# A change to a kernel

A Trainium2 kernel in raw Bass. Each change is traced through the code before it is run; then its result is given, and at the end why.

## The inputs

From the reference program:

~~~python
kernel_name = 'mk_adaln_ffn_d2_seqx_r8_d4e09d'
~~~

The reference program's inputs, by name, type and shape:

~~~text
x: float32 [4, 256, 256]
cond_2048: float32 [4, 256]
L0_cond_W_ih: float32 [256, 768]
L0_cond_W_hh: float32 [256, 768]
L0_cond_b_ih: float32 [768]
L0_cond_b_hh: float32 [768]
L0_ffn_router_w: float32 [256, 8]
L0_ffn_gate_up_w: float32 [8, 256, 256]
L0_ffn_down_w: float32 [8, 128, 256]
L0_ffn_shared_gate_w: float32 [256, 128]
L0_ffn_shared_up_w: float32 [256, 128]
L0_ffn_shared_down_w: float32 [128, 256]
L1_cond_b: float32 [256]
L1_ffn_router_w: float32 [8, 256]
L1_ffn_down_w: float32 [8, 16, 256]
L1_ffn_up_w: float32 [8, 256, 16]
~~~

## The kernel

This version passes the check below. Parts that the changes do not touch are left out, as marked.

~~~python
from contextlib import ExitStack
import concourse.bass as bass
from concourse import mybir
F32 = mybir.dt.float32
ALU = mybir.AluOpType
ACT = mybir.ActivationFunctionType
AX = mybir.AxisListType
P = 128
B = 4
D = 256
T = 256
HALVES = D // P
STEPS = P // B
CHUNKS = T // STEPS
G3 = 3 * D
HB = HALVES * B
QUADS = 4
QF = P // QUADS
E0, I0 = 8, 128
E1, I1 = 8, 16
UNITS = E0 + 1
TAPS = 4
CARRY = (TAPS - 1) * B
def build(nc, x_c, small_d, bias_d, w_ih_d, w_hh_d, r0_d, gu_d, dn_d, sg_d, su_d, sd_d, r1_d, d1_d, u1_d, out_c):
    with ExitStack() as ctx:
        def sb(name, shape, dt=F32):
            return ctx.enter_context(nc.sbuf_tensor(name, shape, dt))
        def bank(name, shape):
            return ctx.enter_context(nc.psum_tensor(name, shape, F32))
        def sem(name):
            return ctx.enter_context(nc.semaphore(name))
        w_ih = sb("w_ih", [P, HALVES, G3])
        w_hh = sb("w_hh", [P, HALVES, G3])
# ... lines 34 to 36 left out
        proj1 = sb("proj1", [P, HALVES, E1 * I1 + E1])
        up1 = sb("up1", [P, D])
        ident = sb("ident", [P, P])
        ones = sb("ones", [P, HALVES, P])
        bias_rows = sb("bias_rows", [1, 2, G3])
        rz_bias = sb("rz_bias", [1, 2 * D])
        neg_b_in = sb("neg_b_in", [P, HALVES])
        neg_b_hn = sb("neg_b_hn", [P, HALVES, B])
        small = sb("small", [P, HALVES, B + 3])
        cond = small[:, :, 0:B]
        b_in, b_hn, conv_b = (small[:, :, B + i] for i in range(3))
        table_warm = sb("table_warm", [P, 1])
        before = sb("before", [P, E0, E0])
        hid = [sb(f"hid{i}", [P, 3 * HB + 2]) for i in range(2)]
        turned_rh = sb("turned_rh", [P, 2 * HALVES * QF])
        turned_z = sb("turned_z", [P, HALVES * QF])
        cand_mul = sb("cand_mul", [P, 3 * HB])
        cand_out = sb("cand_out", [P, 3 * HB])
        upd_mul = sb("upd_mul", [P, 3 * HB])
        cand_in = sb("cand_in", [P, STEPS, 3 * HB])
        gi_rz = sb("gi_rz", [P, 2 * D])
        hist = sb("hist", [P, HALVES, P])
        moe0_x = sb("moe0_x", [P, HALVES, P])
        x_pre = sb("x_pre", [P, HALVES, P])
        x_res = sb("x_res", [P, HALVES, P])
        x1 = sb("x1", [P, HALVES, CARRY + P])
        logits0 = sb("logits0", [P, E0])
        sig0 = sb("sig0", [P, E0])
# ... lines 65 to 80 left out
        gate1 = sb("gate1", [P, E1])
        sig_hx = sb("sig_hx", [P, E1 * I1])
        act1 = sb("act1", [P, E1 * I1])
        gated1 = sb("gated1", [P, E1 * I1])
        gated1_c = sb("gated1_c", [P, P])
        out_sb = sb("out_sb", [P, HALVES, P])
        ps_rh = bank("ps_rh", [P, 512])
        ps_z = bank("ps_z", [P, 512])
        ps_gi = bank("ps_gi", [P, 512])
        ps_gu = bank("ps_gu", [P, 512])
        ps_gu2 = bank("ps_gu2", [P, 512])
        ps_t = bank("ps_t", [P, 512])
        ps_moe0 = bank("ps_moe0", [P, 512])
        ps_moe1 = bank("ps_moe1", [P, 512])
        loaded_gru = sem("loaded_gru")
        loaded_in = sem("loaded_in")
        loaded_small = sem("loaded_small")
        loaded_moe = sem("loaded_moe")
        pool_const = sem("pool_const")
        cleared = sem("cleared")
        biases_ready = sem("biases_ready")
        masks_ready = sem("masks_ready")
        x_pre_loaded = sem("x_pre_loaded")
        x_res_loaded = sem("x_res_loaded")
        stored = sem("stored")
        h_ready = sem("h_ready")
        rh_summed = sem("rh_summed")
        z_summed = sem("z_summed")
        rh_turned = sem("rh_turned")
        z_turned = sem("z_turned")
        cand_parts = sem("cand_parts")
        arg_ready = sem("arg_ready")
        n_ready = sem("n_ready")
        hist_kept = sem("hist_kept")
        gi_used = sem("gi_used")
        gi_summed = sem("gi_summed")
        gi_ready = sem("gi_ready")
        in_summed = sem("in_summed")
        in_ready = sem("in_ready")
        moe0_x_ready = sem("moe0_x_ready")
        logits0_summed = sem("logits0_summed")
# ... lines 122 to 142 left out
        gated1_c_ready = sem("gated1_c_ready")
        moe1_summed = sem("moe1_summed")
        out_ready = sem("out_ready")
        carried = sem("carried")
        WARM_UPS = 6
        SMALL_LOADS, MOE_LOADS = 2, 9
        CLEARS, BIASES, POOL_CONSTS = 8, 2 + B, 5
        CONV_OPS = HALVES * TAPS
        RANK_OPS = 4
        SOFT_OPS = 9
        def gate_cols(w, k, gate, quad):
            cols = w[:, k, gate * D:(gate + 1) * D] if k is not None else w[:, gate * D:(gate + 1) * D]
            return cols.rearrange("p (c q f) -> p c q f", c=HALVES, q=QUADS)[:, :, quad, :]
        def rh_cols(k, quad):
            return w_hh[:, k, :].rearrange("p (g c q f) -> p g c q f", c=HALVES, q=QUADS, f=QF)[:, 0:3:2, :, quad, :]
        def gate_out(ps, quad):
            return ps[QF * quad:QF * quad + B, 0:HALVES * QF].rearrange("p (c f) -> p c f", c=HALVES)
        def hid_cols(i, k=None):
            trip = hid[i % 2][:, 2:2 + 3 * HB].rearrange("p (c b three) -> p c b three", c=HALVES, b=B)
            return trip[:, :, :, 0] if k is None else trip[:, k, :, 0]
        def third(buf, i):
            return buf.rearrange("p (c b three) -> p c b three", c=HALVES, b=B)[:, :, :, i]
        def turned(buf, gate=0):
            cols = buf[:, gate * HALVES * QF:(gate + 1) * HALVES * QF]
            return cols.rearrange("p (c f) -> p c f", c=HALVES)[:, :, 0:B]
        def runs_after(n, least):
            return not isinstance(n, int) or n >= least
        FIRST_LOOP, LAST_LOOP = 2, CHUNKS - 2
        def iterations(eng, run):
            run(0, gru=True, pre=True, moe0=False, moe1=False)
            run(1, gru=True, pre=True, moe0=True, moe1=False)
            with eng.Fori(FIRST_LOOP, LAST_LOOP + 1) as c:
                run(c, gru=True, pre=True, moe0=True, moe1=True)
            run(CHUNKS - 1, gru=True, pre=False, moe0=True, moe1=True)
            run(CHUNKS, gru=False, pre=False, moe0=True, moe1=True)
            run(CHUNKS + 1, gru=False, pre=False, moe0=False, moe1=True)
        TAIL_STEPS = STEPS + 1
        def turn_at(gru):
            return 3 if gru else 4
        def down_at(gru):
            return 5 if gru else 8
        def gu_bank(u, gru):
            return ps_gu if gru or u % 2 == 0 else ps_gu2
        def unit_of(s, at):
            u, rest = divmod(s - at, 3)
            return u if rest == 0 and 0 <= u < UNITS else None
        block = ctx.enter_context(nc.Block())
        @block.sync
        def _(sp):
            sp.dma_start(small[:, :, :], small_d).then_inc(loaded_small, 16)
            sp.dma_start(bias_rows[:, :, :], bias_d).then_inc(loaded_small, 16)
            sp.dma_start(x_pre[:, :, :], x_c[0].rearrange("p (c t) -> p c t", c=HALVES)).then_inc(x_pre_loaded, 16)
            sp.dma_start(w_ih[:, :, :], w_ih_d).then_inc(loaded_in, 16)
            sp.dma_start(w_hh[:, :, :], w_hh_d).then_inc(loaded_gru, 16)
            sp.dma_start(gate_up[:, 1:UNITS, :, :], gu_d).then_inc(loaded_moe, 16)
            sp.dma_start(down[:, 1:UNITS, :], dn_d).then_inc(loaded_moe, 16)
            def run(c, gru, pre, moe0, moe1):
                if pre:
                    sp.wait_ge(in_summed, c + 1)
                    sp.dma_start(x_pre[:, :, :], x_c[c + 1].rearrange("p (c t) -> p c t", c=HALVES))\
                      .then_inc(x_pre_loaded, 16)
                if moe0:
                    if runs_after(c, 2):
                        sp.wait_ge(x1_ready, c - 1)
                    sp.dma_start(x_res[:, :, :], x_c[c - 1].rearrange("p (c t) -> p c t", c=HALVES))\
                      .then_inc(x_res_loaded, 16)
                if moe1:
                    sp.wait_ge(out_ready, c - 1)
                    sp.dma_start(out_c[c - 2].rearrange("p (c t) -> p c t", c=HALVES), out_sb[:, :, :])\
                      .then_inc(stored, 16)
            iterations(sp, run)
            sp.wait_ge(stored, 16 * CHUNKS)
        @block.gpsimd
        def _(pool):
            nc.gpsimd.memset(ident[:, :], 0.0).then_inc(pool_const, 1)
            nc.gpsimd.memset(before[:, :, :], 1.0).then_inc(pool_const, 1)
            nc.gpsimd.memset(ones[:, :, :], 1.0).then_inc(pool_const, 1)
            pool.wait_ge(pool_const, 3)
            nc.gpsimd.affine_select(out=ident[:, :], in_=ident[:, :], compare_op=ALU.not_equal, fill=1.0, base=0,
                                    pattern=[[-1, P]], channel_multiplier=1).then_inc(pool_const, 1)
            nc.gpsimd.affine_select(out=before[:, :, :], in_=before[:, :, :], compare_op=ALU.is_gt, fill=0.0, base=0,
                                    pattern=[[1, E0], [-1, E0]], channel_multiplier=0).then_inc(pool_const, 1)
            def run(c, gru, pre, moe0, moe1):
                if not gru:
                    return
                for s in range(STEPS):
                    pool.wait_ge(h_ready, STEPS * c + s + 2)
                    nc.gpsimd.tensor_tensor(hist[:, :, B * s:B * s + B], hid_cols(s + 1), ones[:, :, 0:B], ALU.mult)\
                      .then_inc(hist_kept, 1)
                if runs_after(c, 1):
                    pool.wait_ge(gu_summed, UNITS * c)
                pool.wait_ge(hist_kept, STEPS * (c + 1))
                nc.gpsimd.tensor_tensor(moe0_x[:, :, :], hist[:, :, :], ones[:, :, :], ALU.mult)\
                  .then_inc(moe0_x_ready, 1)
                pool.wait_ge(moe0_x_ready, c + 1)
            iterations(pool, run)
        @block.scalar
        def _(act):
            def copy_gi(q):
                act.wait_ge(gi_summed, q + 1)
                if runs_after(q, 1):
                    act.wait_ge(gi_used, q)
                nc.scalar.activation(gi_rz[:, :], ps_gi[:, :], ACT.Copy).then_inc(gi_ready, 1)
            def place_in(q):
                act.wait_ge(in_summed, q + 1)
                for half in range(HALVES):
                    dst = cand_in[:, :, :].rearrange("p s (c b three) -> p s c b three", c=HALVES, b=B)
                    nc.scalar.activation(
                        dst[:, :, half, :, 1],
                        ps_moe1[:, half * P:(half + 1) * P].rearrange("p (s b) -> p s b", b=B),
                        ACT.Identity, bias=neg_b_in[:, half:half + 1], scale=-1.0).then_inc(in_ready, 1)
            act.wait_ge(biases_ready, BIASES)
            act.wait_ge(cleared, CLEARS)
            nc.scalar.activation(table_warm[:, :], neg_b_in[:, 0:1], ACT.Sigmoid)
            copy_gi(0)
            place_in(0)
            act.dma_start(router0[:, :, :], r0_d).then_inc(loaded_moe, 16)
            act.dma_start(gate_up[:, 0, :, 0:I0], sg_d).then_inc(loaded_moe, 16)
            act.dma_start(gate_up[:, 0, :, I0:2 * I0], su_d).then_inc(loaded_moe, 16)
            act.dma_start(down[:, 0, :], sd_d).then_inc(loaded_moe, 16)
            act.dma_start(proj1[:, :, 0:E1 * I1], d1_d).then_inc(loaded_moe, 16)
            act.dma_start(proj1[:, :, E1 * I1:E1 * I1 + E1], r1_d).then_inc(loaded_moe, 16)
            act.dma_start(up1[:, :], u1_d).then_inc(loaded_moe, 16)
            def gru_step(c, s):
                n = STEPS * c + s
                act.wait_ge(rh_turned, n + 1)
                nc.scalar.activation(third(cand_mul[:, :], 1), turned(turned_rh), ACT.Sigmoid)\
                  .then_inc(cand_parts, 1)
                act.wait_ge(z_turned, n + 1)
                nc.scalar.activation(third(upd_mul[:, :], 2), turned(turned_z), ACT.Sigmoid)
                act.wait_ge(arg_ready, n + 1)
                trip_in = cand_out[:, :].rearrange("p (j three) -> p j three", three=3)[:, :, 1:3]
                trip_out = hid[s % 2][:, 2:2 + 3 * HB].rearrange("p (j three) -> p j three", three=3)[:, :, 1:3]
                nc.scalar.activation(trip_out, trip_in, ACT.Tanh).then_inc(n_ready, 1)
            def run(c, gru, pre, moe0, moe1):
                for s in range(STEPS if gru else TAIL_STEPS):
                    if gru:
                        gru_step(c, s)
                    if moe0:
                        q = c - 1
                        if s == 2:
                            act.wait_ge(logits0_ready, q + 1)
                            nc.scalar.activation(sig0[:, :], logits0[:, :], ACT.Sigmoid).then_inc(sig0_ready, 1)
                        u = unit_of(s, 1)
                        if u is not None:
                            n = UNITS * q + u
                            act.wait_ge(gu_summed, n + 1)
                            if u == 0:
                                if runs_after(q, 1):
                                    act.wait_ge(hidden0_ready, n)
                                nc.scalar.activation(sig_gate[:, :], gu_bank(u, gru)[:, 0:I0], ACT.Sigmoid)\
                                  .then_inc(sig_gate_ready, 1)
                            else:
                                act.wait_ge(hidden0_ready, n)
                                if u == 1:
                                    act.wait_ge(rank0_step, RANK_OPS * (q + 1))
                                nc.scalar.activation(sig_gate[:, :], gu_bank(u, gru)[:, 0:I0], ACT.Sigmoid,
                                                     scale=probs[:, u - 1:u]).then_inc(sig_gate_ready, 1)
                        u = unit_of(s, turn_at(gru))
                        if u is not None:
                            n = UNITS * q + u
                            act.wait_ge(hidden0_turned, n + 1)
                            if runs_after(n, 1):
                                act.wait_ge(down_summed, n)
                            nc.scalar.activation(hidden0_c[:, :], ps_t[:, 0:P], ACT.Copy).then_inc(hidden0_c_ready, 1)
                    if moe1:
                        q = c - 2
                        if s == 11:
                            act.wait_ge(top1_ready, 2 * (q + 1))
                            nc.scalar.activation(sig_up[:, :], hx1[:, E1 * I1:E1 * I1 + E1], ACT.Sigmoid,
                                                 bias=neg_top1[:, 0:1]).then_inc(exp_ready, 1)
                            nc.scalar.activation(sig_dn[:, :], hx1[:, E1 * I1:E1 * I1 + E1], ACT.Sigmoid,
                                                 bias=top1[:, 0:1], scale=-1.0).then_inc(exp_ready, 1)
                            nc.scalar.activation(sig_hx[:, :], hx1[:, 0:E1 * I1], ACT.Sigmoid).then_inc(sig_hx_ready, 1)
                        if s == 19:
                            act.wait_ge(gated1_turned, q + 1)
                            nc.scalar.activation(gated1_c[:, :], ps_moe1[:, D:D + P], ACT.Copy).then_inc(gated1_c_ready, 1)
                    if pre:
                        if s == STEPS - 2:
                            copy_gi(c + 1)
                        if s == STEPS - 1:
                            place_in(c + 1)
            iterations(act, run)
        @block.vector
        def _(dve):
            for part in (ps_rh[:, 0:2 * HALVES * QF], ps_z[:, 0:HALVES * QF], cand_mul[:, :], upd_mul[:, :],
                         cand_in[:, :, :], hid[0][:, :], hid[1][:, :], x1[:, :, 0:CARRY]):
                nc.vector.memset(part, 0.0).then_inc(cleared, 1)
            dve.wait_ge(loaded_small, 16 * SMALL_LOADS)
            nc.vector.tensor_scalar(neg_b_in[:, :], b_in[:, :], -1.0, None, ALU.mult).then_inc(biases_ready, 1)
            nc.vector.tensor_tensor(rz_bias[:, :], bias_rows[:, 0, 0:2 * D], bias_rows[:, 1, 0:2 * D], ALU.add)\
              .then_inc(biases_ready, 1)
            for b in range(B):
                nc.vector.tensor_scalar(neg_b_hn[:, :, b], b_hn[:, :], -1.0, None, ALU.mult).then_inc(biases_ready, 1)
            dve.wait_ge(cleared, CLEARS)
            nc.vector.memset(third(cand_mul[:, :], 2), -1.0).then_inc(masks_ready, 1)
            nc.vector.memset(third(upd_mul[:, :], 1), 1.0).then_inc(masks_ready, 1)
            nc.vector.tensor_copy(hid_cols(0), cond).then_inc(h_ready, 1)
            dve.wait_ge(biases_ready, BIASES)
            dve.wait_ge(masks_ready, 2)
            dve.wait_ge(pool_const, POOL_CONSTS)
            def turn_rh(n, s):
                dve.wait_ge(rh_summed, n + 1)
                nc.vector.transpose(turned_rh[:, :], ps_rh[:, 0:2 * HALVES * QF]).then_inc(rh_turned, 1)
                dve.wait_ge(rh_turned, n + 1)
                nc.vector.tensor_tensor(third(cand_in[:, s, :], 0), neg_b_hn[:, :, :], turned(turned_rh, 1),
                                        ALU.subtract).then_inc(cand_parts, 1)
            def candidate(c, n, s):
                dve.wait_ge(cand_parts, 2 * (n + 1))
                if s == 0:
                    dve.wait_ge(in_ready, HALVES * (c + 1))
                nc.vector.tensor_tensor_scan(cand_out[:, :], cand_mul[:, :], cand_in[:, s, :], 0.0, ALU.mult, ALU.add)\
                  .then_inc(arg_ready, 1)
            def turn_z(n):
                dve.wait_ge(z_summed, n + 1)
                nc.vector.transpose(turned_z[:, :], ps_z[:, 0:HALVES * QF]).then_inc(z_turned, 1)
            def update(n, s):
                dve.wait_ge(n_ready, n + 1)
                if runs_after(n, 2):
                    dve.wait_ge(hist_kept, n - 1)
                nc.vector.tensor_tensor_scan(hid[(s + 1) % 2][:, 0:3 * HB], upd_mul[:, :],
                                             hid[s % 2][:, 2:2 + 3 * HB], 0.0, ALU.mult, ALU.add).then_inc(h_ready, 1)
            def compare(values, which, op):
                at_j = values[:, None, :].to_broadcast([P, E0, E0])
                at_e = values[:, :, None].to_broadcast([P, E0, E0])
                return nc.vector.tensor_tensor(pairs[:, :, which, :], at_j, at_e, op)
            def unit_hidden(q, u, ps_gu):
                n = UNITS * q + u
                dve.wait_ge(sig_gate_ready, n + 1)
# ... lines 372 to 374 left out
                else:
                    nc.vector.scalar_tensor_tensor(act_gate[:, :], ps_gu[:, 0:I0], probs[:, u - 1:u], sig_gate[:, :],
                                                   ALU.mult, ALU.mult).then_inc(act_gate_ready, 1)
                dve.wait_ge(act_gate_ready, n + 1)
                if runs_after(n, 1):
# ... lines 380 to 383 left out
                else:
                    nc.vector.scalar_tensor_tensor(hidden0[:, :], ps_gu[:, I0:2 * I0], probs[:, u - 1:u],
                                                   act_gate[:, :], ALU.mult, ALU.mult).then_inc(hidden0_ready, 1)
            def moe0_part(q, s, gru):
                if s == 2:
                    dve.wait_ge(logits0_summed, q + 1)
                    nc.vector.tensor_copy(logits0[:, :], ps_t[:, 0:E0]).then_inc(logits0_ready, 1)
                if s == 3:
                    dve.wait_ge(logits0_ready, q + 1)
                    compare(logits0, 0, ALU.is_gt)
                    compare(logits0, 1, ALU.is_equal).then_inc(rank0_step, 1)
                    dve.wait_ge(rank0_step, RANK_OPS * q + 1)
                    nc.vector.tensor_tensor(pairs[:, :, 1, :], pairs[:, :, 1, :], before[:, :, :], ALU.mult)\
                      .then_inc(rank0_step, 1)
                if s == 4:
                    dve.wait_ge(rank0_step, RANK_OPS * q + 2)
                    nc.vector.tensor_reduce(rank[:, :], pairs[:, :, :, :], AX.XY, ALU.add).then_inc(rank0_step, 1)
                    dve.wait_ge(rank0_step, RANK_OPS * q + 3)
                    dve.wait_ge(sig0_ready, q + 1)
                    nc.vector.scalar_tensor_tensor(probs[:, :], rank[:, :], 1.5, sig0[:, :], ALU.is_lt, ALU.mult)\
                      .then_inc(rank0_step, 1)
                u = unit_of(s, 2)
                if u is not None:
                    unit_hidden(q, u, gu_bank(u, gru))
                if s == (STEPS - 2 if gru else TAIL_STEPS - 1):
                    dve.wait_ge(down_summed, UNITS * (q + 1))
                    dve.wait_ge(x_res_loaded, 16 * (q + 1))
                    if runs_after(q, 1):
                        dve.wait_ge(carried, q)
                    nc.vector.tensor_tensor(x1[:, :, CARRY:CARRY + P],
                                            ps_moe0[:, 0:D].rearrange("p (c t) -> p c t", c=HALVES), x_res[:, :, :],
                                            ALU.add).then_inc(x1_ready, 1)
            def conv(q, tap):
                for half in range(HALVES):
# ... lines 418 to 424 left out
                    else:
                        dve.wait_ge(conv_step, CONV_OPS * q + HALVES * (tap - 1) + half + 1)
                        nc.vector.scalar_tensor_tensor(y[:, half, :], src, w, y[:, half, :], ALU.mult, ALU.add)\
                          .then_inc(conv_step, 1)
            def soft_before(q, k):
                dve.wait_ge(soft_step, SOFT_OPS * q + k - 1)
            def moe1_part(q, s):
# ... lines 432 to 435 left out
                if s == 10:
                    dve.wait_ge(proj1_summed, q + 1)
                    nc.vector.tensor_copy(hx1[:, :], ps_moe1[:, 0:E1 * I1 + E1]).then_inc(hx1_ready, 1)
                    dve.wait_ge(hx1_ready, q + 1)
                    nc.vector.tensor_reduce(top1[:, :], hx1[:, E1 * I1:E1 * I1 + E1], AX.X, ALU.max)\
                      .then_inc(top1_ready, 1)
                    dve.wait_ge(top1_ready, 2 * q + 1)
                    nc.vector.tensor_scalar(neg_top1[:, :], top1[:, :], -1.0, None, ALU.mult).then_inc(top1_ready, 1)
                if s == 12:
                    dve.wait_ge(exp_ready, 2 * (q + 1))
                    nc.vector.reciprocal(sig_dn[:, :], sig_dn[:, :]).then_inc(soft_step, 1)
                    soft_before(q, 2)
                    nc.vector.tensor_tensor(expd[:, :], sig_up[:, :], sig_dn[:, :], ALU.mult).then_inc(soft_step, 1)
                    soft_before(q, 3)
                    nc.vector.tensor_reduce(total[:, :], expd[:, :], AX.X, ALU.add).then_inc(soft_step, 1)
                if s == 13:
                    soft_before(q, 4)
# ... lines 453 to 463 left out
                if s == 16:
                    soft_before(q, 8)
                    nc.vector.tensor_reduce(rank[:, :], pairs[:, :, :, :], AX.XY, ALU.add).then_inc(soft_step, 1)
                    soft_before(q, 9)
                    nc.vector.scalar_tensor_tensor(gate1[:, :], rank[:, :], 1.5, weights[:, :], ALU.is_lt, ALU.mult)\
# ... lines 469 to 479 left out
                if s == 24:
# ... lines 481 to 483 left out
                    nc.vector.tensor_tensor(out_sb[:, :, :], ps_moe1[:, 0:D].rearrange("p (c t) -> p c t", c=HALVES),
                                            x1[:, :, CARRY:CARRY + P], ALU.add).then_inc(out_ready, 1)
                if s == 25:
                    nc.vector.tensor_copy(x1[:, :, 0:CARRY], x1[:, :, P:P + CARRY]).then_inc(carried, 1)
            def run(c, gru, pre, moe0, moe1):
                for s in range(STEPS if gru else TAIL_STEPS):
                    if gru:
                        n = STEPS * c + s
                        turn_rh(n, s)
                        turn_z(n)
                        candidate(c, n, s)
                        update(n, s)
                    if moe0:
                        moe0_part(c - 1, s, gru)
                    if moe1:
                        moe1_part(c - 2, s)
            iterations(dve, run)
        @block.tensor
        def _(pe):
            def input_rz(q, s, ps, gate):
                for quad in range(QUADS):
                    last = nc.tensor.matmul(gate_out(ps, quad), ident[:, B * s:B * s + B],
                                            gate_cols(gi_rz, None, gate, quad), start=True, stop=False,
                                            skip_group_check=True)
                return last
            def input_parts(q, s):
                n = STEPS * q + s
                if s == 0:
                    pe.wait_ge(gi_ready, q + 1)
                if runs_after(n, 1):
                    pe.wait_ge(rh_turned, n)
                input_rz(q, s, ps_rh, 0)
                if runs_after(n, 1):
                    pe.wait_ge(z_turned, n)
                last = input_rz(q, s, ps_z, 1)
                if s == STEPS - 1:
                    last.then_inc(gi_used, 1)
            def gru_step(c, s):
                n = STEPS * c + s
                pe.wait_ge(h_ready, n + 1)
                for k in range(HALVES):
                    for quad in range(QUADS):
                        dst = ps_rh[QF * quad:QF * quad + B, 0:2 * HALVES * QF]
                        last = nc.tensor.matmul(dst.rearrange("p (g c f) -> p g c f", g=2, c=HALVES), hid_cols(s, k),
                                                rh_cols(k, quad), start=False, stop=(k == HALVES - 1),
                                                skip_group_check=True)
                last.then_inc(rh_summed, 1)
                for k in range(HALVES):
                    for quad in range(QUADS):
                        last = nc.tensor.matmul(gate_out(ps_z, quad), hid_cols(s, k), gate_cols(w_hh, k, 1, quad),
                                                start=False, stop=(k == HALVES - 1), skip_group_check=True)
                last.then_inc(z_summed, 1)
            COLS = 4
            PRE_PARTS = COLS + HALVES * COLS
            def pre_rz(q, j):
                if j == 0:
                    if runs_after(q, 1):
                        pe.wait_ge(gi_ready, q)
                k, col = j // COLS - 1, j % COLS
                dst = ps_gi[:, P * col:P * (col + 1)]
                if k < 0:
                    nc.tensor.matmul(dst, ones[0:1, 0, :], rz_bias[0:1, P * col:P * (col + 1)], start=(col == 0),
                                     stop=False, skip_group_check=True)
                    return
                if j == COLS:
                    pe.wait_ge(x_pre_loaded, 16 * (q + 1))
                last = nc.tensor.matmul(dst, x_pre[:, k, :], w_ih[:, k, P * col:P * (col + 1)], start=False,
                                        stop=(k == HALVES - 1), skip_group_check=True)
                if j == PRE_PARTS - 1:
                    last.then_inc(gi_summed, 1)
            def pre_in(q, j, moe1_done):
                half, k = j // HALVES, j % HALVES
                if j == 0:
                    if runs_after(q, 1):
                        pe.wait_ge(in_ready, HALVES * q)
                    if moe1_done is not None:
                        pe.wait_ge(out_ready, moe1_done)
                last = nc.tensor.matmul(ps_moe1[:, half * P:(half + 1) * P],
                                        w_ih[:, k, 2 * D + half * P:2 * D + (half + 1) * P], x_pre[:, k, :],
                                        start=(j == 0), stop=(k == HALVES - 1), skip_group_check=True)
                if j == 2 * HALVES - 1:
                    last.then_inc(in_summed, 1)
            def moe0_part(q, s, gru):
                u = unit_of(s, 0)
                if u is not None:
                    n = UNITS * q + u
                    if u == 0:
                        pe.wait_ge(moe0_x_ready, q + 1)
                    if gru and runs_after(n, 1):
                        pe.wait_ge(hidden0_ready, n)
                    elif not gru:
                        pe.wait_ge(hidden0_ready, n - 1)
                    nc.tensor.matmul(gu_bank(u, gru)[:, 0:2 * I0], moe0_x[:, 0, :], gate_up[:, u, 0, :], start=True, stop=False)
                u = unit_of(s, 1)
                if u is not None:
                    last = nc.tensor.matmul(gu_bank(u, gru)[:, 0:2 * I0], moe0_x[:, 1, :], gate_up[:, u, 1, :], start=False,
                                            stop=True)
                    last.then_inc(gu_summed, 1)
                if s == 2:
                    if runs_after(q, 1):
                        pe.wait_ge(hidden0_c_ready, UNITS * q)
                    for k in range(HALVES):
                        last = nc.tensor.matmul(ps_t[:, 0:E0], moe0_x[:, k, :], router0[:, k, :], start=(k == 0),
                                                stop=(k == HALVES - 1))
                    last.then_inc(logits0_summed, 1)
                u = unit_of(s, turn_at(gru))
                if u is not None:
                    n = UNITS * q + u
                    pe.wait_ge(hidden0_ready, n + 1)
                    if u == 0:
                        pe.wait_ge(logits0_ready, q + 1)
                    else:
                        pe.wait_ge(hidden0_c_ready, n)
                    nc.tensor.transpose(ps_t[:, 0:P], hidden0[:, :], ident[:, :]).then_inc(hidden0_turned, 1)
                u = unit_of(s, down_at(gru))
                if u is not None:
                    n = UNITS * q + u
                    pe.wait_ge(hidden0_c_ready, n + 1)
                    if u == 0 and runs_after(q, 1):
                        pe.wait_ge(x1_ready, q)
                    for half in range(HALVES):
                        last = nc.tensor.matmul(ps_moe0[:, half * P:(half + 1) * P],
                                                down[:, u, half * P:(half + 1) * P], hidden0_c[:, :],
                                                start=(u == 0 and half == 0), stop=(u == UNITS - 1),
                                                skip_group_check=True)
                    last.then_inc(down_summed, 1)
            def moe1_part(q, s):
                if s in (8, 10):
                    k = (8, 10).index(s)
                    if k == 0:
                        pe.wait_ge(conv_step, CONV_OPS * (q + 1))
                        placed = min(q + 3, CHUNKS) if isinstance(q, int) else q + 3
                        pe.wait_ge(in_ready, HALVES * placed)
                        if runs_after(q, 1):
                            pe.wait_ge(out_ready, q)
                    last = nc.tensor.matmul(ps_moe1[:, 0:E1 * I1 + E1], y[:, k, :], proj1[:, k, :], start=(k == 0),
                                            stop=(k == HALVES - 1))
                    if k == HALVES - 1:
                        last.then_inc(proj1_summed, 1)
                if s == 19:
                    pe.wait_ge(gated1_ready, q + 1)
                    pe.wait_ge(hx1_ready, q + 1)
                    nc.tensor.transpose(ps_moe1[:, D:D + P], gated1[:, :], ident[:, :]).then_inc(gated1_turned, 1)
                if s in (20, 22):
                    half = (20, 22).index(s)
# ... lines 629 to 632 left out
                    if half == HALVES - 1:
                        last.then_inc(moe1_summed, 1)
            RZ_AT = (1, 4, 5, 7, 11, 13, 14, 16, 17, 23, 25, 28)
            IN_AT = (26, 28, 28, 30)
            def pre_part(q, s, moe1_done):
                for j, at in enumerate(RZ_AT):
                    if at == s:
                        pre_rz(q, j)
                for j, at in enumerate(IN_AT):
                    if at == s:
                        pre_in(q, j, moe1_done)
            def keep_warm():
                nc.tensor.matmul(ps_gu2[:, 0:D], ident[:, :], ones[:, :, :], start=True, stop=True)
            def run(c, gru, pre, moe0, moe1):
                if isinstance(c, int) and c == 1:
                    pe.wait_ge(loaded_moe, 16 * MOE_LOADS)
                for s in range(STEPS if gru else TAIL_STEPS):
                    if gru:
                        gru_step(c, s)
                    if moe0:
                        moe0_part(c - 1, s, gru)
                    if moe1:
                        moe1_part(c - 2, s)
                    if pre:
                        pre_part(c + 1, s, c - 1 if moe1 else None)
                    if gru and not moe0:
                        keep_warm()
                    if gru and s < STEPS - 1:
                        input_parts(c, s + 1)
                    elif pre:
                        input_parts(c + 1, 0)
            pe.wait_ge(pool_const, POOL_CONSTS)
            for _ in range(WARM_UPS):
                keep_warm()
            pe.wait_ge(biases_ready, BIASES)
            pe.wait_ge(cleared, CLEARS)
            pe.wait_ge(loaded_in, 16)
            for j in range(PRE_PARTS):
# ... lines 671 to 676 left out
def kernel(x, cond_2048, L0_cond_W_ih, L0_cond_W_hh, L0_cond_b_ih, L0_cond_b_hh, L0_ffn_router_w, L0_ffn_gate_up_w,
# ... lines 678 to 682 left out
    def halves(w):
        w = np.asarray(w)
        return w.reshape((HALVES, P) + w.shape[1:]).swapaxes(0, 1)
# ... lines 686 to 705 left out
    args = [nc.dram_tensor(name, a.shape, mybir.dt.from_np(a.dtype), kind="ExternalInput").ap()
            for name, a in arrays.items()]
    out = nc.dram_tensor("out_c", (CHUNKS, P, D), F32, kind="ExternalOutput").ap()
# ... lines 709 to 712 left out
~~~

## The check

Each version is built for the chip and then run in the instruction-level simulator with its race detector on. The run must end, and the outputs must be finite and agree with the reference within bounds. A version can fail by a data race, a semaphore race, a deadlock, NaN or inf, wrong values, a read of memory that it has not written, or a refusal by the build. The simulator fills memory that was never written with NaN and refuses most reads of bytes that still belong to an earlier tile.

## Change 1, to the kernel above

~~~diff
--- before.py
+++ after.py
@@ -16,6 +16,7 @@
 HB = HALVES * B
 QUADS = 4
 QF = P // QUADS
+BLOCK = HALVES * QF
 E0, I0 = 8, 128
 E1, I1 = 8, 16
 UNITS = E0 + 1
@@ -40,20 +41,18 @@
         ones = sb("ones", [P, HALVES, P])
         bias_rows = sb("bias_rows", [1, 2, G3])
         rz_bias = sb("rz_bias", [1, 2 * D])
-        neg_b_in = sb("neg_b_in", [P, HALVES])
-        neg_b_hn = sb("neg_b_hn", [P, HALVES, B])
         small = sb("small", [P, HALVES, B + 3])
         cond = small[:, :, 0:B]
         b_in, b_hn, conv_b = (small[:, :, B + i] for i in range(3))
         table_warm = sb("table_warm", [P, 1])
         before = sb("before", [P, E0, E0])
         hid = [sb(f"hid{i}", [P, 3 * HB + 2]) for i in range(2)]
-        turned_rh = sb("turned_rh", [P, 2 * HALVES * QF])
-        turned_z = sb("turned_z", [P, HALVES * QF])
-        cand_mul = sb("cand_mul", [P, 3 * HB])
-        cand_out = sb("cand_out", [P, 3 * HB])
-        upd_mul = sb("upd_mul", [P, 3 * HB])
-        cand_in = sb("cand_in", [P, STEPS, 3 * HB])
+        turned_r = sb("turned_r", [P, BLOCK])
+        z_rows = sb("z_rows", [P, BLOCK])
+        cand_mul = sb("cand_mul", [P, 4 * HB])
+        cand_in = sb("cand_in", [P, (STEPS - 1) * 4 * HB + 4 * BLOCK])
+        cand_out = sb("cand_out", [P, 4 * HB])
+        upd_mul = sb("upd_mul", [P, 3 * BLOCK])
         gi_rz = sb("gi_rz", [P, 2 * D])
         hist = sb("hist", [P, HALVES, P])
         moe0_x = sb("moe0_x", [P, HALVES, P])
@@ -84,11 +83,11 @@
         gated1 = sb("gated1", [P, E1 * I1])
         gated1_c = sb("gated1_c", [P, P])
         out_sb = sb("out_sb", [P, HALVES, P])
-        ps_rh = bank("ps_rh", [P, 512])
+        ps_r = bank("ps_r", [P, 512])
+        ps_hn = bank("ps_hn", [P, 512])
         ps_z = bank("ps_z", [P, 512])
         ps_gi = bank("ps_gi", [P, 512])
         ps_gu = bank("ps_gu", [P, 512])
-        ps_gu2 = bank("ps_gu2", [P, 512])
         ps_t = bank("ps_t", [P, 512])
         ps_moe0 = bank("ps_moe0", [P, 512])
         ps_moe1 = bank("ps_moe1", [P, 512])
@@ -104,13 +103,14 @@
         x_res_loaded = sem("x_res_loaded")
         stored = sem("stored")
         h_ready = sem("h_ready")
-        rh_summed = sem("rh_summed")
+        r_summed = sem("r_summed")
+        hn_summed = sem("hn_summed")
         z_summed = sem("z_summed")
-        rh_turned = sem("rh_turned")
-        z_turned = sem("z_turned")
+        r_turned = sem("r_turned")
+        z_rows_ready = sem("z_rows_ready")
         cand_parts = sem("cand_parts")
         arg_ready = sem("arg_ready")
-        n_ready = sem("n_ready")
+        upd_parts = sem("upd_parts")
         hist_kept = sem("hist_kept")
         gi_used = sem("gi_used")
         gi_summed = sem("gi_summed")
@@ -146,25 +146,27 @@
         carried = sem("carried")
         WARM_UPS = 6
         SMALL_LOADS, MOE_LOADS = 2, 9
-        CLEARS, BIASES, POOL_CONSTS = 8, 2 + B, 5
+        CLEARS, BIASES, POOL_CONSTS = 10, 1 + HALVES, 5
         CONV_OPS = HALVES * TAPS
         RANK_OPS = 4
         SOFT_OPS = 9
         def gate_cols(w, k, gate, quad):
             cols = w[:, k, gate * D:(gate + 1) * D] if k is not None else w[:, gate * D:(gate + 1) * D]
             return cols.rearrange("p (c q f) -> p c q f", c=HALVES, q=QUADS)[:, :, quad, :]
-        def rh_cols(k, quad):
-            return w_hh[:, k, :].rearrange("p (g c q f) -> p g c q f", c=HALVES, q=QUADS, f=QF)[:, 0:3:2, :, quad, :]
         def gate_out(ps, quad):
-            return ps[QF * quad:QF * quad + B, 0:HALVES * QF].rearrange("p (c f) -> p c f", c=HALVES)
+            return ps[QF * quad:QF * quad + B, 0:BLOCK].rearrange("p (c f) -> p c f", c=HALVES)
+        def slot(buf, slots, i):
+            return buf.rearrange("p (b c n) -> p c b n", c=HALVES, n=slots)[:, :, :, i]
         def hid_cols(i, k=None):
-            trip = hid[i % 2][:, 2:2 + 3 * HB].rearrange("p (c b three) -> p c b three", c=HALVES, b=B)
-            return trip[:, :, :, 0] if k is None else trip[:, k, :, 0]
-        def third(buf, i):
-            return buf.rearrange("p (c b three) -> p c b three", c=HALVES, b=B)[:, :, :, i]
-        def turned(buf, gate=0):
-            cols = buf[:, gate * HALVES * QF:(gate + 1) * HALVES * QF]
-            return cols.rearrange("p (c f) -> p c f", c=HALVES)[:, :, 0:B]
+            h = slot(hid[i % 2][:, 2:2 + 3 * HB], 3, 0)
+            return h if k is None else h[:, k, :]
+        def turned_slot(buf, slots, i):
+            return buf.rearrange("p (f c n) -> p c f n", c=HALVES, n=slots)[:, :, :, i]
+        def halves_of(block):
+            return block.rearrange("p (c f) -> p c f", c=HALVES)
+        def step_slots(i, half):
+            steps = cand_in[:, 0:STEPS * 4 * HB].rearrange("p (s b c n) -> p s b c n", s=STEPS, b=B, c=HALVES)
+            return steps[:, :, :, half, i]
         def runs_after(n, least):
             return not isinstance(n, int) or n >= least
         FIRST_LOOP, LAST_LOOP = 2, CHUNKS - 2
@@ -182,7 +184,7 @@
         def down_at(gru):
             return 5 if gru else 8
         def gu_bank(u, gru):
-            return ps_gu if gru or u % 2 == 0 else ps_gu2
+            return ps_gu if gru or u % 2 == 0 else ps_z
         def unit_of(s, at):
             u, rest = divmod(s - at, 3)
             return u if rest == 0 and 0 <= u < UNITS else None
@@ -246,14 +248,12 @@
             def place_in(q):
                 act.wait_ge(in_summed, q + 1)
                 for half in range(HALVES):
-                    dst = cand_in[:, :, :].rearrange("p s (c b three) -> p s c b three", c=HALVES, b=B)
-                    nc.scalar.activation(
-                        dst[:, :, half, :, 1],
-                        ps_moe1[:, half * P:(half + 1) * P].rearrange("p (s b) -> p s b", b=B),
-                        ACT.Identity, bias=neg_b_in[:, half:half + 1], scale=-1.0).then_inc(in_ready, 1)
-            act.wait_ge(biases_ready, BIASES)
+                    nc.scalar.activation(step_slots(2, half),
+                                         ps_moe1[:, half * P:(half + 1) * P].rearrange("p (s b) -> p s b", b=B),
+                                         ACT.Identity, bias=b_in[:, half:half + 1]).then_inc(in_ready, 1)
+            act.wait_ge(loaded_small, 16 * SMALL_LOADS)
             act.wait_ge(cleared, CLEARS)
-            nc.scalar.activation(table_warm[:, :], neg_b_in[:, 0:1], ACT.Sigmoid)
+            nc.scalar.activation(table_warm[:, :], b_in[:, 0:1], ACT.Sigmoid)
             copy_gi(0)
             place_in(0)
             act.dma_start(router0[:, :, :], r0_d).then_inc(loaded_moe, 16)
@@ -265,15 +265,15 @@
             act.dma_start(up1[:, :], u1_d).then_inc(loaded_moe, 16)
             def gru_step(c, s):
                 n = STEPS * c + s
-                act.wait_ge(rh_turned, n + 1)
-                nc.scalar.activation(third(cand_mul[:, :], 1), turned(turned_rh), ACT.Sigmoid)\
+                act.wait_ge(r_turned, n + 1)
+                nc.scalar.activation(slot(cand_mul[:, :], 4, 2), halves_of(turned_r[:, :])[:, :, 0:B], ACT.Sigmoid)\
                   .then_inc(cand_parts, 1)
-                act.wait_ge(z_turned, n + 1)
-                nc.scalar.activation(third(upd_mul[:, :], 2), turned(turned_z), ACT.Sigmoid)
+                act.wait_ge(z_summed, n + 1)
+                nc.scalar.activation(z_rows[:, :], ps_z[:, 0:BLOCK], ACT.Sigmoid).then_inc(z_rows_ready, 1)
                 act.wait_ge(arg_ready, n + 1)
-                trip_in = cand_out[:, :].rearrange("p (j three) -> p j three", three=3)[:, :, 1:3]
+                four_in = cand_out[:, :].rearrange("p (j four) -> p j four", four=4)[:, :, 2:4]
                 trip_out = hid[s % 2][:, 2:2 + 3 * HB].rearrange("p (j three) -> p j three", three=3)[:, :, 1:3]
-                nc.scalar.activation(trip_out, trip_in, ACT.Tanh).then_inc(n_ready, 1)
+                nc.scalar.activation(trip_out, four_in, ACT.Tanh, scale=-1.0).then_inc(upd_parts, 1)
             def run(c, gru, pre, moe0, moe1):
                 for s in range(STEPS if gru else TAIL_STEPS):
                     if gru:
@@ -325,42 +325,44 @@
             iterations(act, run)
         @block.vector
         def _(dve):
-            for part in (ps_rh[:, 0:2 * HALVES * QF], ps_z[:, 0:HALVES * QF], cand_mul[:, :], upd_mul[:, :],
-                         cand_in[:, :, :], hid[0][:, :], hid[1][:, :], x1[:, :, 0:CARRY]):
+            for part in (ps_r[:, 0:BLOCK], ps_hn[:, 0:BLOCK], ps_z[:, 0:BLOCK], cand_mul[:, :], upd_mul[:, 0:3 * HB], hid[0][:, :], hid[1][:, :], x1[:, :, 0:CARRY]):
                 nc.vector.memset(part, 0.0).then_inc(cleared, 1)
+            for half in range(HALVES):
+                nc.vector.memset(step_slots(3, half), 0.0).then_inc(cleared, 1)
             dve.wait_ge(loaded_small, 16 * SMALL_LOADS)
-            nc.vector.tensor_scalar(neg_b_in[:, :], b_in[:, :], -1.0, None, ALU.mult).then_inc(biases_ready, 1)
             nc.vector.tensor_tensor(rz_bias[:, :], bias_rows[:, 0, 0:2 * D], bias_rows[:, 1, 0:2 * D], ALU.add)\
               .then_inc(biases_ready, 1)
-            for b in range(B):
-                nc.vector.tensor_scalar(neg_b_hn[:, :, b], b_hn[:, :], -1.0, None, ALU.mult).then_inc(biases_ready, 1)
             dve.wait_ge(cleared, CLEARS)
-            nc.vector.memset(third(cand_mul[:, :], 2), -1.0).then_inc(masks_ready, 1)
-            nc.vector.memset(third(upd_mul[:, :], 1), 1.0).then_inc(masks_ready, 1)
+            nc.vector.memset(slot(cand_mul[:, :], 4, 1), 1.0).then_inc(masks_ready, 1)
+            nc.vector.memset(slot(cand_mul[:, :], 4, 3), -1.0).then_inc(masks_ready, 1)
+            nc.vector.memset(slot(upd_mul[:, 0:3 * HB], 3, 1), 1.0).then_inc(masks_ready, 1)
             nc.vector.tensor_copy(hid_cols(0), cond).then_inc(h_ready, 1)
+            for half in range(HALVES):
+                nc.vector.tensor_copy(step_slots(0, half), b_hn[:, half:half + 1, None].to_broadcast([P, STEPS, B]))\
+                  .then_inc(biases_ready, 1)
             dve.wait_ge(biases_ready, BIASES)
-            dve.wait_ge(masks_ready, 2)
+            dve.wait_ge(masks_ready, 3)
             dve.wait_ge(pool_const, POOL_CONSTS)
             def turn_rh(n, s):
-                dve.wait_ge(rh_summed, n + 1)
-                nc.vector.transpose(turned_rh[:, :], ps_rh[:, 0:2 * HALVES * QF]).then_inc(rh_turned, 1)
-                dve.wait_ge(rh_turned, n + 1)
-                nc.vector.tensor_tensor(third(cand_in[:, s, :], 0), neg_b_hn[:, :, :], turned(turned_rh, 1),
-                                        ALU.subtract).then_inc(cand_parts, 1)
+                dve.wait_ge(r_summed, n + 1)
+                nc.vector.transpose(turned_r[:, :], ps_r[:, 0:BLOCK]).then_inc(r_turned, 1)
+                dve.wait_ge(hn_summed, n + 1)
+                nc.vector.transpose(turned_slot(cand_in[:, 4 * HB * s:4 * HB * s + 4 * BLOCK], 4, 1),
+                                    halves_of(ps_hn[:, 0:BLOCK])).then_inc(cand_parts, 1)
             def candidate(c, n, s):
                 dve.wait_ge(cand_parts, 2 * (n + 1))
                 if s == 0:
                     dve.wait_ge(in_ready, HALVES * (c + 1))
-                nc.vector.tensor_tensor_scan(cand_out[:, :], cand_mul[:, :], cand_in[:, s, :], 0.0, ALU.mult, ALU.add)\
-                  .then_inc(arg_ready, 1)
+                nc.vector.tensor_tensor_scan(cand_out[:, :], cand_mul[:, :], cand_in[:, 4 * HB * s:4 * HB * (s + 1)],
+                                             0.0, ALU.mult, ALU.add).then_inc(arg_ready, 1)
             def turn_z(n):
-                dve.wait_ge(z_summed, n + 1)
-                nc.vector.transpose(turned_z[:, :], ps_z[:, 0:HALVES * QF]).then_inc(z_turned, 1)
+                dve.wait_ge(z_rows_ready, n + 1)
+                nc.vector.transpose(turned_slot(upd_mul[:, :], 3, 2), halves_of(z_rows[:, :])).then_inc(upd_parts, 1)
             def update(n, s):
-                dve.wait_ge(n_ready, n + 1)
+                dve.wait_ge(upd_parts, 2 * (n + 1))
                 if runs_after(n, 2):
                     dve.wait_ge(hist_kept, n - 1)
-                nc.vector.tensor_tensor_scan(hid[(s + 1) % 2][:, 0:3 * HB], upd_mul[:, :],
+                nc.vector.tensor_tensor_scan(hid[(s + 1) % 2][:, 0:3 * HB], upd_mul[:, 0:3 * HB],
                                              hid[s % 2][:, 2:2 + 3 * HB], 0.0, ALU.mult, ALU.add).then_inc(h_ready, 1)
             def compare(values, which, op):
                 at_j = values[:, None, :].to_broadcast([P, E0, E0])
@@ -490,8 +492,8 @@
                     if gru:
                         n = STEPS * c + s
                         turn_rh(n, s)
+                        candidate(c, n, s)
                         turn_z(n)
-                        candidate(c, n, s)
                         update(n, s)
                     if moe0:
                         moe0_part(c - 1, s, gru)
@@ -511,28 +513,23 @@
                 if s == 0:
                     pe.wait_ge(gi_ready, q + 1)
                 if runs_after(n, 1):
-                    pe.wait_ge(rh_turned, n)
-                input_rz(q, s, ps_rh, 0)
+                    pe.wait_ge(r_turned, n)
+                input_rz(q, s, ps_r, 0)
                 if runs_after(n, 1):
-                    pe.wait_ge(z_turned, n)
+                    pe.wait_ge(z_rows_ready, n)
                 last = input_rz(q, s, ps_z, 1)
                 if s == STEPS - 1:
                     last.then_inc(gi_used, 1)
             def gru_step(c, s):
                 n = STEPS * c + s
                 pe.wait_ge(h_ready, n + 1)
-                for k in range(HALVES):
-                    for quad in range(QUADS):
-                        dst = ps_rh[QF * quad:QF * quad + B, 0:2 * HALVES * QF]
-                        last = nc.tensor.matmul(dst.rearrange("p (g c f) -> p g c f", g=2, c=HALVES), hid_cols(s, k),
-                                                rh_cols(k, quad), start=False, stop=(k == HALVES - 1),
-                                                skip_group_check=True)
-                last.then_inc(rh_summed, 1)
-                for k in range(HALVES):
-                    for quad in range(QUADS):
-                        last = nc.tensor.matmul(gate_out(ps_z, quad), hid_cols(s, k), gate_cols(w_hh, k, 1, quad),
-                                                start=False, stop=(k == HALVES - 1), skip_group_check=True)
-                last.then_inc(z_summed, 1)
+                for ps, gate, summed in ((ps_r, 0, r_summed), (ps_hn, 2, hn_summed), (ps_z, 1, z_summed)):
+                    for k in range(HALVES):
+                        for quad in range(QUADS):
+                            last = nc.tensor.matmul(gate_out(ps, quad), hid_cols(s, k), gate_cols(w_hh, k, gate, quad),
+                                                    start=(gate == 2 and k == 0), stop=(k == HALVES - 1),
+                                                    skip_group_check=True)
+                    last.then_inc(summed, 1)
             COLS = 4
             PRE_PARTS = COLS + HALVES * COLS
             def pre_rz(q, j):
@@ -642,7 +639,7 @@
                     if at == s:
                         pre_in(q, j, moe1_done)
             def keep_warm():
-                nc.tensor.matmul(ps_gu2[:, 0:D], ident[:, :], ones[:, :, :], start=True, stop=True)
+                nc.tensor.matmul(ps_gu[:, 0:D], ident[:, :], ones[:, :, :], start=True, stop=True)
             def run(c, gru, pre, moe0, moe1):
                 if isinstance(c, int) and c == 1:
                     pe.wait_ge(loaded_moe, 16 * MOE_LOADS)
~~~

### Trace

1. The diff in order.
- Constant `BLOCK` = 64.
- SBUF: `neg_b_in` and `neg_b_hn` go. `turned_r`, `z_rows` [P,64], `cand_mul`/`cand_out` [P,32], `cand_in` [P,31*32+256=1248] and `upd_mul` [P,192] come.
- PSUM: `ps_rh` splits into `ps_r` and `ps_hn`; `ps_gu2` goes.
- Semaphores: `r_summed`, `hn_summed`, `r_turned`, `z_rows_ready` and `upd_parts` replace five; CLEARS is 10, BIASES 3.
- View helpers move from (c b three) to (b c n). `gu_bank` uses `ps_z` in the tail.
- ScalarE: `place_in`, the z sigmoid straight from `ps_z`, tanh with scale -1.
- VectorE: memsets, strided transposes, `candidate` before `turn_z`.
- TensorE: three gate groups; `keep_warm` into `ps_gu`.

2. Banks: r, hn, z, gi, gu, t, moe0, moe1 make eight, each 512 fp32, so PSUM is exactly full. SBUF growth: `cand_in` +1920 bytes, `upd_mul` +672, two 32-byte rises, `turned_r` -256, the neg buffers out. About 2.3 KiB net, small.

3. Counts. `cleared`: eight parts in the tuple plus two `step_slots(3, half)` memsets = 10. `biases_ready`: one for `rz_bias` plus two copies = 3. `masks_ready`: three memsets, wait 3. `loaded_small`: two DMAs, and both ScalarE and VectorE wait for the full 32. All agree.

4. Indices. `slot(buf,4,i)` is (b*2+c)*4+i. `step_slots` is s*32+b*8+c*4+i. `turned_slot(...,4,1)` is (f*2+c)*4+1 with f in 0..31. For f<4 it equals the slot for b=f. At s=31 the window is 992..1247, within 1248. For `upd_mul`, (f*2+c)*3+2 reaches 191, within 192.

5. Do the transposes put the right value there? Each works on 32x32 blocks. A gate lies at partition 32q+b, column 32c+j. After it, partition 32q+j holds (c, f=b). `gate_cols` splits D as (c q f), so unit c*128+32q+j lands on partition 32q+j of half c, which is the `hid` layout. Input and output are both [P,2,32] views, with blocks along c. The Trainium skill does say that VectorE's transpose is in 32x32 blocks; it does not say that a stepped SBUF output is barred.

6. Does the long window destroy later data? Step 0 writes slot 1 for steps 0..7; f=4..31 carries rows 4..31 of `ps_hn`, memset to 0 and never named by a matmul. Only slot 1 is touched. Step 1 rewrites its own slot 1 before its scan. Step 31 spills into columns 1024 and up, which no scan reads. Slots 0, 2 and 3 survive every step, so the next chunk still finds `b_hn` and zero.

7. Arithmetic of the candidate. Multipliers per slot are 0, 1, r, -1; inputs are b_hn, hn, gi_n+b_in, 0. States: b_hn; b_hn+hn; a=r*(b_hn+hn)+gi_n+b_in; -a. Tanh with scale -1 over slots 2:4 gives -n, n into `hid` slots 1, 2. Update multipliers 0, 1, z: h; h-n; z*(h-n)+n. The output at 3j+2 is the next slot 0 at 2+3j. This is the GRU.

8. Are all scan inputs written first? Slot 0 of `cand_in` is waited through `biases_ready`; slot 3 through `cleared`; slot 2 at s==0 through `in_ready` HALVES*(c+1); slot 1 through `cand_parts`. `cand_mul` is memset whole, then masked; `upd_mul` columns 0:24 are memset, masked, then slot 2 transposed. `z_rows` is written on all 128 rows from a `ps_z` memset over 0:64. Nothing unwritten is read.

9. PSUM groups. `ps_r` and `ps_z`: `input_rz` has start=True per quadrant, then start=False. `ps_hn`: start=True at k=0 for four quadrants, k=1 adds. By the Trainium skill's PSUM page, clearing is per bank and quadrant, so quadrant 1's start does not disturb quadrant 0. Each quadrant holds one group per bank.

10. Could TensorE overwrite a bank still read? `ps_r` for step 1: `wait_ge(r_turned, 1)`, the transpose of step 0. `ps_z` for step 1: `wait_ge(z_rows_ready, 1)`, ScalarE's read at step 0. `ps_hn` at step 1 has no wait of its own, but `h_ready` >= 2 needs update 0, which follows candidate 0, which waited `cand_parts` 2, including the hn transpose. At n=100 the same chain holds with 101. While VectorE reads `ps_r`, TensorE is in `ps_hn` or `ps_z`, other banks.

11. `cand_parts` and `upd_parts` each have two incrementing engines. Can step n+1's increment meet step n's wait? ScalarE's next r sigmoid needs `r_turned` n+2, issued after update n. VectorE's next parts also follow it. Its next tanh needs `arg_ready` n+2. So 2(n+1) means precisely both parts of step n.

12. WAR places. `z_rows`: ScalarE rewrites at n+1 after `r_turned` n+2, and VectorE had waited for `turn_z(n)` via `upd_parts`. `upd_mul` slot 2 at n+1: `z_rows_ready` follows `z_summed`, which follows `h_ready` n+2, hence update n. `turned_r`, `cand_mul` slot 2 and `cand_out` follow the same chain. `hid[(s+1)%2]` at update n: TensorE's step n-1 reads ended before; Pool's are held by `hist_kept` n-1.

13. `place_in(c+1)` at s=31 writes slot 2 after ScalarE's own `arg_ready` wait for step 31, so the last scan is finished. The transpose of the next chunk's step 0 may overlap it, but touches slot 1 only: disjoint bytes. At start, the slot 0 copies on VectorE overlap `place_in(0)` on slot 2, also disjoint.

14. Is there a cycle? VectorE: r transpose, hn transpose, candidate, turn_z, update. ScalarE: r sigmoid, z sigmoid (needs only `z_summed`), tanh. TensorE sums all three gates after `h_ready` alone. At s=30, `copy_gi` waits `gi_used`, raised after TensorE's `z_rows_ready` 32c+31, already given by ScalarE's step 30. No cycle.

15. Tail: `ps_z` takes odd units at c=CHUNKS. Unit 0 waits `moe0_x_ready`, which follows the last `hist_kept` and `h_ready`, hence the last ScalarE read of `ps_z`. No GRU read follows. Tail alternation and waits remain as for two distinct banks.

16. `keep_warm` writes `ps_gu` only before and during c=0; the first unit's start=True comes later on the same queue, and TensorE writes land in issue order by the Trainium skill. Readers wait `gu_summed`.

17. Operands: `b_in[:, half:half+1]` is a [P,1] fp32 bias in `small`, loaded. `b_hn[:, half:half+1, None]` broadcasts [P,1,1] to [P,32,4], matching `step_slots`. VectorE takes one PSUM tensor input at most. The left-out lines of conv, moe1_part, unit_hidden and kernel are not judged.

18. Weighing: no fault found. The riskiest access is the strided hn transpose that spills over eight steps; it closes because it writes only slot 1 and each step rewrites slot 1 before the wait on `cand_parts` in `candidate`. What remains is whether the builder takes a 3-D transpose view. The forecast is a pass.

Verdict before the run: it passes the check (chance of passing: 86 in 100).

### Result

The version passed the check.

## Why change 1 passed

A near version failed with a data race:

~~~text
PsumBankConflict: PSUM bank conflict (core 0): DVE READ(ps_rh) and the earlier PE WRITE(ps_rh) both use PSUM bank 0, partitions 0-31, and nothing orders them: the earlier instruction is PE instruction #39 and engine DVE is only synchronized with PE instructions through #38.
Prior Instruction I-3768 :  PE Matmult out=[dt.float32@ps_rh_set+64:[[512, 4], [1, 64]]] in=[dt.float32@w_hh_set+1280:[[1536, 128], [128, 2], [1, 32]], dt.float32@hid0_set+5:[[26, 128], [6, 4]]] start_tensor_calc=False stop_tensor_calc=True tile_size=(128, 32) tile_position=(0, 0) 
[cut]
~~~

From that version to this one (the hunks that bear on the fault; 5 others are left out):

~~~diff
--- before.py
+++ after.py
@@ -84,9 +84,9 @@
         gated1_c = sb("gated1_c", [P, P])
         out_sb = sb("out_sb", [P, HALVES, P])
-        ps_rh = bank("ps_rh", [P, 512])
+        ps_r = bank("ps_r", [P, 512])
+        ps_hn = bank("ps_hn", [P, 512])
         ps_z = bank("ps_z", [P, 512])
         ps_gi = bank("ps_gi", [P, 512])
         ps_gu = bank("ps_gu", [P, 512])
-        ps_gu2 = bank("ps_gu2", [P, 512])
         ps_t = bank("ps_t", [P, 512])
         ps_moe0 = bank("ps_moe0", [P, 512])
@@ -154,9 +154,6 @@
             cols = w[:, k, gate * D:(gate + 1) * D] if k is not None else w[:, gate * D:(gate + 1) * D]
             return cols.rearrange("p (c q f) -> p c q f", c=HALVES, q=QUADS)[:, :, quad, :]
-        def rh_cols(k, quad):
-            return w_hh[:, k, :].rearrange("p (g c q f) -> p g c q f", c=HALVES, q=QUADS, f=QF)[:, 0:3:2, :, quad, :]
-        def gate_out(ps, quad, block=0):
-            cols = ps[QF * quad:QF * quad + B, BLOCK * block:BLOCK * (block + 1)]
-            return cols.rearrange("p (c f) -> p c f", c=HALVES)
+        def gate_out(ps, quad):
+            return ps[QF * quad:QF * quad + B, 0:BLOCK].rearrange("p (c f) -> p c f", c=HALVES)
         def slot(buf, slots, i):
             return buf.rearrange("p (b c n) -> p c b n", c=HALVES, n=slots)[:, :, :, i]
@@ -349,8 +346,8 @@
             def turn_rh(n, s):
                 dve.wait_ge(r_summed, n + 1)
-                nc.vector.transpose(turned_r[:, :], ps_rh[:, 0:BLOCK]).then_inc(r_turned, 1)
+                nc.vector.transpose(turned_r[:, :], ps_r[:, 0:BLOCK]).then_inc(r_turned, 1)
                 dve.wait_ge(hn_summed, n + 1)
                 nc.vector.transpose(turned_slot(cand_in[:, 4 * HB * s:4 * HB * s + 4 * BLOCK], 4, 1),
-                                    halves_of(ps_rh[:, BLOCK:2 * BLOCK])).then_inc(cand_parts, 1)
+                                    halves_of(ps_hn[:, 0:BLOCK])).then_inc(cand_parts, 1)
             def candidate(c, n, s):
                 dve.wait_ge(cand_parts, 2 * (n + 1))
@@ -527,21 +524,11 @@
                 n = STEPS * c + s
                 pe.wait_ge(h_ready, n + 1)
-                for quad in range(QUADS):
-                    dst = ps_rh[QF * quad:QF * quad + B, 0:2 * BLOCK]
-                    nc.tensor.matmul(dst.rearrange("p (g c f) -> p g c f", g=2, c=HALVES), hid_cols(s, 0),
-                                     rh_cols(0, quad), start=False, stop=False, skip_group_check=True)
-                for quad in range(QUADS):
-                    last = nc.tensor.matmul(gate_out(ps_rh, quad), hid_cols(s, 1), gate_cols(w_hh, 1, 0, quad),
-                                            start=False, stop=True, skip_group_check=True)
-                last.then_inc(r_summed, 1)
-                for quad in range(QUADS):
-                    last = nc.tensor.matmul(gate_out(ps_rh, quad, 1), hid_cols(s, 1), gate_cols(w_hh, 1, 2, quad),
-                                            start=False, stop=True, skip_group_check=True)
-                last.then_inc(hn_summed, 1)
-                for k in range(HALVES):
-                    for quad in range(QUADS):
-                        last = nc.tensor.matmul(gate_out(ps_z, quad), hid_cols(s, k), gate_cols(w_hh, k, 1, quad),
-                                                start=False, stop=(k == HALVES - 1), skip_group_check=True)
-                last.then_inc(z_summed, 1)
+                for ps, gate, summed in ((ps_r, 0, r_summed), (ps_hn, 2, hn_summed), (ps_z, 1, z_summed)):
+                    for k in range(HALVES):
+                        for quad in range(QUADS):
+                            last = nc.tensor.matmul(gate_out(ps, quad), hid_cols(s, k), gate_cols(w_hh, k, gate, quad),
+                                                    start=(gate == 2 and k == 0), stop=(k == HALVES - 1),
+                                                    skip_group_check=True)
+                    last.then_inc(summed, 1)
             COLS = 4
             PRE_PARTS = COLS + HALVES * COLS
~~~

The easiest place to break is in `turn_rh`: VectorE reads the r sums while TensorE still computes the hn sums. Here r and hn have separate banks, `ps_r` and `ps_hn`. `dve.wait_ge(r_summed, n + 1)` therefore covers every write to the bank being read, and `dve.wait_ge(hn_summed, n + 1)` covers the other. The next writes are held by `pe.wait_ge(r_turned, n)` for `ps_r`. For `ps_hn` they are held by `h_ready`, which follows `update`, `candidate` and the hn transpose.

The near version made the same early read of `ps_rh[:, 0:BLOCK]` after `r_summed`, then issued `gate_out(ps_rh, quad, 1)` into that bank. The message shows this pair. I-3768 writes at `ps_rh_set+64`, from `w_hh_set+1280` (k=1, gate 2, quadrant 0) and `hid0_set+5` (half 1). That is the first hn matmul after the r group. VectorE was synchronized only through #38, and the write is #39. The columns are disjoint.

The deciding rule is in the message and on the Trainium skill's PSUM page: two engines on one bank and 32-partition quadrant must be ordered, whatever the columns. Freeing `ps_gu2` paid for the extra bank. The base kernel also kept both gates in `ps_rh`, but was protected by one `rh_summed` raised after all of those matmuls.

The trace in hindsight. The forecast was right. Step 10 decided it, with other banks under the early r read; steps 6 and 11 to 13 close the spill and the shared counts.

Three false statements, none decisive. Step 1: "replace five": the five new semaphores replace four, `rh_summed`, `rh_turned`, `z_turned` and `n_ready`. Step 10: "TensorE is in `ps_hn` or `ps_z`": nothing holds TensorE there until `input_parts`, so it may run on into `moe0_part`, in `ps_gu`, `ps_t` or `ps_moe0`; the banks still differ from `ps_r`. Step 13: at the start the slot 0 copies do not overlap `place_in(0)`; it waits for `in_summed`, and TensorE reaches those matmuls only after `pe.wait_ge(biases_ready, BIASES)`, which counts both copies, so they are already finished.

Step 18 ranked the spilling transpose as riskiest, while the near run shows bank sharing was the sharper risk. The pass settles that build and simulator take the 3-D strided transposes; on the chip, not run. Step 17 set the left-out lines aside.

To carry over. When one wait for a PSUM bank is split so a reader may start on part of the sums, check whether later matmuls still write that bank and quadrant; disjoint columns do not make it safe.
